# A change to a kernel

A Trainium2 kernel in raw Bass for eight cores. Each change is traced through the code before it is run; then its result is given, and at the end why.

## The inputs

From the reference program:

~~~python
kernel_name = 'mk_hybrid_d2_jaxref_r8_1127d9'
~~~

The reference program's inputs, by name, type and shape, before any split over the cores:

~~~text
L0_attn_a_resid_pre: float32 [8, 256, 256]
L0_attn_a_Wq: float32 [2048, 256]
L0_attn_a_Wk: float32 [2048, 256]
L0_attn_a_Wv: float32 [2048, 256]
L0_attn_a_Wo: float32 [256, 2048]
L0_attn_b_attn_norm_w: float32 [256]
L0_attn_b_Wq: float32 [256, 256]
L0_attn_b_Wk: float32 [256, 256]
L0_attn_b_Wv: float32 [256, 256]
L0_attn_b_Wg: float32 [256, 256]
L0_attn_b_Wo: float32 [256, 256]
L0_attn_b_conv_wq: float32 [256, 4]
L0_attn_b_conv_wk: float32 [256, 4]
L0_attn_b_conv_wv: float32 [256, 4]
L0_attn_b_gnorm_w: float32 [32]
L0_attn_b_mlp_norm_w: float32 [256]
L0_attn_b_W_gate: float32 [256, 704]
L0_attn_b_W_down: float32 [352, 256]
L0_ffn_router_w: float32 [16, 256]
L0_ffn_w_gate: float32 [16, 256, 176]
L0_ffn_w_up: float32 [16, 256, 176]
L0_ffn_w_down: float32 [16, 176, 256]
L0_ffn_sh_gate: float32 [256, 704]
L0_ffn_sh_up: float32 [256, 704]
L0_ffn_sh_down: float32 [704, 256]
L0_ffn_sh_gate_w: float32 [256, 1]
L1_attn_a_Wq: float32 [2048, 256]
L1_attn_a_Wk: float32 [2048, 256]
L1_attn_a_Wv: float32 [2048, 256]
L1_attn_a_Wg: float32 [2048, 256]
L1_attn_a_Wo: float32 [256, 2048]
L1_attn_a_Ws1: float32 [16, 256]
L1_attn_a_Ws2: float32 [1024, 16]
L1_attn_a_bs2: float32 [1024]
L1_attn_a_g_norm_weight: float32 [128]
L1_attn_b_norm_w: float32 [256]
L1_attn_b_select_proj_w: float32 [256, 256]
L1_attn_b_select_proj_b: float32 [256]
L1_attn_b_select_gate: float32 [256]
L1_attn_b_x_proj_w: float32 [384, 256]
L1_attn_b_dt_proj_w: float32 [256, 128]
L1_attn_b_dt_proj_b: float32 [256]
L1_attn_b_A_log: float32 [256, 128]
L1_attn_b_D_param: float32 [256]
L1_attn_b_out_proj_w: float32 [256, 256]
L1_ffn_gate_w: float32 [8, 256]
L1_ffn_w1: float32 [8, 176, 256]
L1_ffn_w2: float32 [8, 256, 176]
L1_ffn_w3: float32 [8, 176, 256]
L1_ffn_sw1: float32 [352, 256]
L1_ffn_sw2: float32 [256, 352]
L1_ffn_sw3: float32 [352, 256]
~~~

## The kernel

This version passes the check below. Parts that the changes do not touch are left out, as marked.

~~~python
from contextlib import ExitStack
import numpy as np
import concourse.bass as bass
from concourse import mybir
F32 = mybir.dt.float32
BF16 = mybir.dt.bfloat16
F32R = mybir.dt.float32r
ALU = mybir.AluOpType
ACT = mybir.ActivationFunctionType
AX = mybir.AxisListType.X
P = 128
CORES = 8
S, D = 256, 256
KC = D // P
CT = S // P
LN_EPS = 1e-5
CAUSAL = S + P
class Chain:
    def __init__(self, eng, sem):
        self.eng, self.sem, self.k = eng, sem, 0
    def mark(self, ins):
        ins.then_inc(self.sem, 1)
        self.k += 1
    def wait(self, carrier=None):
# ... lines 25 to 64 left out
class Shared:
    def __init__(self, nc, ctx, dram):
# ... lines 67 to 70 left out
        self.xT = sb("xT", [P, KC, S])
        self.bn = sb("bn", [P, CT, 6])
# ... lines 73 to 75 left out
        self.ident = sb("ident", [P, P])
        self.identb = sb("identb", [P, P], BF16)
        self.scratch, self.warm = sb("scratch", [P, 1]), sb("warm", [P, 1])
# ... lines 79 to 81 left out
        self.var_ready, self.rstd_ready, self.x_taken, self.normed, self.cleared = (
            ctx.enter_context(nc.semaphore(name)) for name in ("var_ready", "rstd_ready", "x_taken", "normed", "cleared"))
        self.norms = self.takes = self.clears = 0
        self.sems = [[]]
        self.chain = Chain(nc.vector, ctx.enter_context(nc.semaphore("own")))
# ... lines 87 to 101 left out
def dve_layer_norm(nc, sh, dve, chain, x, x_taken):
    if x is not None:
        for j in range(CT):
            chain.mark(nc.vector.bn_stats(sh.bn[:, j, :], x[:, j, :]))
    chain.wait(carrier=sh.scratch[:, :])
    for j in range(CT):
        chain.mark(nc.vector.bn_aggr(sh.moments[:, j, :], sh.bn[:, j, :]))
    chain.wait()
    nc.vector.tensor_scalar(sh.var_eps[:, :], sh.moments[:, :, 1], LN_EPS, None, ALU.add).then_inc(sh.var_ready, 1)
    if x_taken:
        dve.wait_ge(sh.x_taken, sh.takes)
    sh.norms += 1
    if sh.clears:
        dve.wait_ge(sh.cleared, sh.clears)
    dve.wait_ge(sh.rstd_ready, sh.norms)
    for j in range(CT):
        nc.vector.tensor_scalar(sh.xn[:, j, :], sh.x[:, j, :], sh.moments[:, j, 0:1], sh.rstd[:, j:j + 1],
                                ALU.subtract, ALU.mult).then_inc(sh.normed, 1)
def pe_residual(nc, sh, out):
    nc.tensor.matmul(out, sh.ident[:, :], sh.x[:, :, :], start=True, stop=False, skip_group_check=True)
def act_first_table(nc, sh):
    nc.scalar.activation(sh.warm[:, :], sh.minus_half[:, 0:1], ACT.Exp)
def act_finish(nc, sh, act, outs):
    act.wait_ge(sh.var_ready, sh.norms + 1)
    for x, out in outs:
        last = nc.scalar.activation(x, out, ACT.Copy)
    last.then_inc(sh.x_taken, 1)
    sh.takes += 1
# ... lines 130 to 133 left out
    nc.tensor.matmul(bank, highs[0], highs[1], start=start, stop=False, **kw)
    nc.tensor.matmul(bank, highs[0], lows[1], start=False, stop=False, **kw)
    return nc.tensor.matmul(bank, lows[0], highs[1], start=False, stop=stop, **kw)
# ... lines 137 to 139 left out
    for kc in range(KC):
# ... lines 141 to 146 left out
        for kc in range(KC):
# ... lines 148 to 150 left out
def pe_stay_busy(nc, sh, bank, products):
    source = sh.ident[:, :].rearrange("p (a t) -> p a t", a=1).broadcast_to([P, 4, P])
    for _ in range(products):
        nc.tensor.matmul(bank.rearrange(BANK4[len(bank.shape)], t=P), sh.ident[:, :], source, start=True, stop=True,
                         skip_group_check=True)
BANK4 = {2: "p (a t) -> p a t", 3: "p a (b t) -> p (a b) t"}
def load_stage(nc, sh, following):
    x_in, cleared = sh.sem("x_in"), sh.sem("ld_cleared")
    sh.ident_ready = sh.sem("ld_ident")
    block = sh.block
    @block.sync
    def _(sp):
# ... lines 163 to 165 left out
    def _(act):
# ... lines 167 to 169 left out
    def _(pool):
        nc.gpsimd.memset(sh.minus_half[:, :], -0.5).then_inc(cleared, 1)
        nc.gpsimd.memset(sh.ident[:, :], 0.0).then_inc(cleared, 1)
# ... lines 173 to 179 left out
    def _(dve):
# ... lines 181 to 188 left out
def l0_attention_block(nc, sh, loads, following):
# ... lines 190 to 205 left out
    with ExitStack() as ctx:
        sb = lambda name, shape, dt=F32: ctx.enter_context(nc.sbuf_tensor(f"a0_{name}", shape, dt))
        ps = lambda name, shape: ctx.enter_context(nc.psum_tensor(f"a0_{name}", shape, F32))
# ... lines 209 to 224 left out
        def _(sp):
# ... lines 226 to 233 left out
        def _(pe):
# ... lines 235 to 271 left out
            def values(h):
# ... lines 273 to 276 left out
                nc.tensor.matmul(zb[:, 0, :], v[:, h // 2 % 2, 0, h % 2, :], probsT[:, h % 2, 0:S], start=True, stop=False,
                                 skip_group_check=True)
                nc.tensor.matmul(zb[:, 0, P:S], v[:, h // 2 % 2, 1, h % 2, :], probsT[:, h % 2, S:CAUSAL], start=False, stop=True,
                                 skip_group_check=True).then_inc(z_done, 1)
# ... lines 281 to 316 left out
        def _(act):
            def high_qk(h):
# ... lines 319 to 321 left out
                nc.scalar.activation(w_h[:, h % SPLIT, 0:2, :], w[:, h % RING, 0:2, :], ACT.Copy).then_inc(qk_high, 1)
            def high_vo(h):
                if h >= SPLIT:
                    act.wait_ge(wo_done, h - SPLIT + 1)
                nc.scalar.activation(w_h[:, h % SPLIT, 2:4, :], w[:, h % RING, 2:4, :], ACT.Copy).then_inc(vo_high, 1)
            def take_qk(h):
# ... lines 328 to 330 left out
                nc.scalar.activation(q[:, h % 2, :], qkb[h % 2][:, 0, :], ACT.Copy, scale=SCALE).then_inc(q_ready, 1)
                nc.scalar.activation(k[:, h % 2, :], qkb[h % 2][:, 1, :], ACT.Copy).then_inc(k_ready, 1)
            def take_v(pair):
# ... lines 334 to 336 left out
                nc.scalar.activation(v[:, pair % 2, :, :, :], vb[pair % 2][:, :, :].rearrange("p j (a e) -> p j a e", a=2),
                                     ACT.Copy).then_inc(v_ready, 1)
# ... lines 339 to 348 left out
            for kc in range(KC):
                act.wait_ge(xT_banked, kc + 1)
                nc.scalar.activation(x_h[:, kc, :], qkb[kc][:, 0, :], ACT.Copy).then_inc(x_high, 1)
# ... lines 352 to 375 left out
        def _(pool):
# ... lines 377 to 398 left out
        def _(dve):
# ... lines 400 to 467 left out
def ffn_block(nc, sh, loads, following, table_next, tag, weights, experts, top, n_tiles, shared, gated):
# ... lines 469 to 471 left out
    BANKS, RING, SPLITS = 4, FFN_RING, 7
# ... lines 473 to 475 left out
    s = lambda name: sh.sem(f"{tag}_{name}")
# ... lines 477 to 484 left out
    with ExitStack() as ctx:
        sb = lambda name, shape, dt=F32: ctx.enter_context(nc.sbuf_tensor(f"{tag}_{name}", shape, dt))
        ps = lambda name, shape, dt=F32: ctx.enter_context(nc.psum_tensor(f"{tag}_{name}", shape, dt))
# ... lines 488 to 513 left out
        def _(sp):
# ... lines 515 to 526 left out
        def _(pe):
            def gate_up(t):
# ... lines 529 to 532 left out
                for a in range(2):
                    for kc in range(KC):
                        cols = slice((a * KC + kc) * P, (a * KC + kc + 1) * P)
# ... lines 536 to 544 left out
            def project(t):
# ... lines 546 to 549 left out
                for j in range(CT):
                    cols = slice(j * P, (j + 1) * P)
                    last = pe_three(nc, out[j][:, :], (hidden_h[:, t % HIDDEN, cols], w_h[:, t % SPLITS, GU:GU + D]),
                                    (hidden_l[:, t % HIDDEN, cols], w_l[:, t % SPLITS, GU:GU + D]),
                                    t in starts, t in ends, skip_group_check=True)
# ... lines 555 to 590 left out
        def _(act):
            def high(t):
# ... lines 593 to 595 left out
                nc.scalar.activation(w_h[:, t % SPLITS, :], w[:, t % RING, :], ACT.Copy).then_inc(w_high, 1)
# ... lines 597 to 601 left out
            def high_hidden(t):
# ... lines 603 to 605 left out
                nc.scalar.activation(hidden_h[:, t % HIDDEN, :], hidden(t), ACT.Copy).then_inc(hidden_high, 1)
# ... lines 607 to 609 left out
            nc.scalar.activation(sh.xT[:, 0, :], gu[0][:, 0, :], ACT.Copy).then_inc(xT_even, 1)
            nc.scalar.activation(x_h[:, 0, :], gu[0][:, 0, :], ACT.Copy).then_inc(x_high, 1)
            act.wait_ge(xT_odd, 1)
            nc.scalar.activation(x_h[:, 1, :], gu[1][:, 0, :], ACT.Copy).then_inc(x_high, 1)
# ... lines 614 to 616 left out
            nc.scalar.activation(exps[:, :, :], logit[:, :, :], ACT.Exp).then_inc(exps_done, 1)
# ... lines 618 to 638 left out
        def _(pool):
# ... lines 640 to 650 left out
        def _(dve):
# ... lines 652 to 701 left out
            nc.vector.tensor_copy(sh.xT[:, 1, :], gu[1][:, 0, :]).then_inc(xT_odd, 1)
# ... lines 703 to 720 left out
            for t in range(T):
# ... lines 722 to 725 left out
                if gated and t == SHARED - 1:
                    dve.wait_ge(down_done, SHARED)
                    for j in range(CT):
                        nc.vector.scalar_tensor_tensor(out=sh.x[:, j, :], in0=out[j][:, :], scalar=gate[:, j:j + 1],
                                                       in1=sh.x[:, j, :], op0=ALU.mult, op1=ALU.add).then_inc(shared_added, 1)
# ... lines 731 to 759 left out
    loads.cols, loads.cols_in = c(d["rt_cols"], [P, KC, 3 * RT_TAPS + 2])
# ... lines 761 to 769 left out
def retention_block(nc, sh, loads, following):
# ... lines 771 to 784 left out
    with ExitStack() as ctx:
        sb = lambda name, shape, dt=F32: ctx.enter_context(nc.sbuf_tensor(f"rt_{name}", shape, dt))
        ps = lambda name: ctx.enter_context(nc.psum_tensor(f"rt_{name}", [P, 2, 2 * S], F32))
        wqkvg, wo, w_gate, w_down = loads.wqkvg, loads.wo, loads.w_gate, loads.w_down
        swap, rope, decay, cols, gnw = loads.swap, loads.rope, loads.decay, loads.cols, loads.gnw
# ... lines 790 to 809 left out
        both = lambda bank: bank[:, :, 0:S]
        flat = lambda t: t.rearrange("p j e -> p (j e)")
        @block.sync
        def _(sp):
# ... lines 814 to 817 left out
        def _(pe):
# ... lines 819 to 862 left out
            def values(h):
                pe.wait_ge(a_ready, h + 1)
                m, i = divmod(h, HT)
                for kb in range(CT):
                    queries = (slice(0, S), slice(S, CAUSAL))[kb]
                    last = nc.tensor.matmul(E[:, m, kb * P:S], v[:, kb, m, i * P:(i + 1) * P], ad[:, h % 4, queries],
                                            start=i == 0 and kb == 0, stop=i == HT - 1 and kb == CT - 1,
                                            skip_group_check=True)
# ... lines 871 to 885 left out
            pe_stay_busy(nc, sh, E[:, 0, :], 6)
# ... lines 887 to 895 left out
            pe_stay_busy(nc, sh, E[:, 0, :], 3)
# ... lines 897 to 908 left out
            for j in range(CT):
                nc.tensor.matmul(E[:, j, 0:D], sh.ident[:, :], sh.x[:, j, :], start=True, stop=False, skip_group_check=True)
                nc.tensor.matmul(E[:, j, 0:D], sh.ident[:, :], hh[:, j, :], start=False, stop=False, skip_group_check=True)
            for t in range(MT):
                pe.wait_ge(hidden_ready, t + 1)
                for j in range(CT):
                    last = nc.tensor.matmul(E[:, j, 0:D], act_g[:, t, j * P:(j + 1) * P], w_down[:, t, :],
                                            start=False, stop=t == MT - 1, skip_group_check=True)
            last.then_inc(down_done, 1)
            pe_stay_busy(nc, sh, A[:, 0, :], 4)
        @block.scalar
        def _(act):
# ... lines 921 to 934 left out
            for kc in range(KC):
                last = nc.scalar.activation(sh.xT[:, kc, :], A[:, kc, 0:S], ACT.Copy, scale=cols[:, kc, 12:13])
            last.then_inc(xT_ready, 1)
            for a, bank in enumerate((Bk, C, E)):
                act.wait_ge(proj_done, a + 1)
                nc.scalar.activation(raw[:, a, :, TAPS - 1:TAPS - 1 + S], both(bank), ACT.Copy).then_inc(raw_ready, 1)
# ... lines 941 to 950 left out
            for m in range(KC):
                act.wait_ge(oT_done, m + 1)
                nc.scalar.activation(oT[:, m, :], E[:, m, 0:S], ACT.Copy).then_inc(oT_ready, 1)
# ... lines 954 to 956 left out
            nc.scalar.activation(featT[:, :, :], both(Bk), ACT.Copy).then_inc(turned_ready, 1)
# ... lines 958 to 960 left out
            for kc in range(KC):
                last = nc.scalar.activation(featT[:, kc, :], Bk[:, kc, 0:S], ACT.Copy, scale=cols[:, kc, 13:14])
# ... lines 963 to 967 left out
            act_finish(nc, sh, act, [(sh.x[:, :, :], both(E))])
        @block.gpsimd
        def _(pool):
# ... lines 971 to 976 left out
            for m in range(KC):
                for i in range(TAPS):
                    last = nc.gpsimd.tensor_scalar(taps[:, m, i, :], sh.ident[:, :], cols[:, m, 2 * TAPS + i:2 * TAPS + i + 1],
# ... lines 980 to 992 left out
        def _(dve):
            chain = sh.chain
            def mean_square(width, count):
                nc.vector.tensor_scalar(ms[:, 0:width], ms[:, 0:width] if width > CT else squares[:, :], 1.0 / count, EPS,
                                        ALU.mult, ALU.add).then_inc(ms_ready, 1)
# ... lines 998 to 1007 left out
            for a in range(2):
                dve.wait_ge(raw_ready, a + 1)
                for i in range(TAPS):
                    for m in range(KC):
                        tap = cols[:, m, a * TAPS + i:a * TAPS + i + 1]
# ... lines 1013 to 1015 left out
                        else:
                            ins = nc.vector.scalar_tensor_tensor(out=conv[:, a, m, :], in0=shifted, scalar=tap,
                                                                 in1=conv[:, a, m, :], op0=ALU.mult, op1=ALU.add)
                        if i < TAPS - 1:
                            chain.mark(ins)
# ... lines 1021 to 1023 left out
            for a, bank in enumerate((Bk, C)):
                dve.wait_ge(swap_done, a + 1)
                chain.link(nc.vector.tensor_tensor(sines[:, :, :], both(bank),
                                                   rope[:, 1, :].rearrange("p (a t) -> p a t", a=1).broadcast_to([P, KC, S]),
                                                   ALU.mult))
                dve.wait_ge(cosed, a + 1)
                nc.vector.tensor_tensor(flat(turned[:, a, :, :]), flat(turned[:, a, :, :]), flat(sines[:, :, :]),
                                        ALU.add).then_inc(rot_ready, 1)
# ... lines 1032 to 1038 left out
            chain.mark(nc.vector.tensor_tensor(gate[:, :, :], gate[:, :, :],
                                               gnw[:, :].rearrange("p (a e) -> p a e", a=1).broadcast_to([P, CT, D]), ALU.mult))
            dve.wait_ge(sq_done, 2)
            chain.link(nc.vector.tensor_reduce(ms[:, :], flat(square[:, :, :]).rearrange("p (g e) -> p g e", e=DK),
                                               AX, ALU.add))
# ... lines 1044 to 1046 left out
            nc.vector.tensor_tensor(
                flat(og[:, :, :]).rearrange("p (g e) -> p g e", e=DK), flat(og[:, :, :]).rearrange("p (g e) -> p g e", e=DK),
                rr[:, :].rearrange("p (g a) -> p g a", a=1).broadcast_to([P, CT * H, DK]), ALU.mult).then_inc(og_ready, 1)
            dve.wait_ge(wo_done, 1)
            nc.vector.tensor_tensor(hh[:, :, :], sh.xn[:, :, :], both(C), ALU.add).then_inc(h_ready, 1)
# ... lines 1052 to 1060 left out
            dve_layer_norm(nc, sh, dve, chain, both(E), True)
# ... lines 1062 to 1071 left out
def l1_attention_block(nc, sh, loads, following):
# ... lines 1073 to 1078 left out
    WV, WO, W_END = 2 * D, 4 * D, 5 * D
# ... lines 1080 to 1099 left out
    with ExitStack() as ctx:
        sb = lambda name, shape, dt=F32: ctx.enter_context(nc.sbuf_tensor(f"a1_{name}", shape, dt))
        ps = lambda name: ctx.enter_context(nc.psum_tensor(f"a1_{name}_bank", [P, 2 * S], F32))
# ... lines 1103 to 1138 left out
        def _(sp):
# ... lines 1140 to 1146 left out
        def _(pe):
            def project_qk(h):
# ... lines 1149 to 1151 left out
                for a_ in range(2):
                    for kc in range(KC):
                        cols = slice(a_ * D + kc * P, a_ * D + (kc + 1) * P)
                        last = pe_three(nc, pair[:, a_, :], (w_h[:, h % SPLIT, cols], x_h[:, kc, :]),
                                        (w_l[:, h % SPLIT, cols], x_l[:, kc, :]), kc == 0, kc == KC - 1)
                last.then_inc(qk_done, 1)
            def project_vg(h, j):
# ... lines 1159 to 1163 left out
                for kc in range(KC):
                    last = pe_three(nc, vg[:, j, :, :], (x_h[:, kc, tokens], both(w_h, kc)),
                                    (x_l[:, kc, tokens], both(w_l, kc)), kc == 0, kc == KC - 1,
                                    skip_group_check=True)
                if j == CT - 1:
                    last.then_inc(vg_done, 1)
            def slots(group, t):
                if group:
                    pe.wait_ge(ok_read, t + 1)
                for j in range(CT):
                    last = nc.tensor.matmul(slotb[:, j, :], low[:, j * P:(j + 1) * P],
                                            ws2[:, group * GROUP * M:(group + 1) * GROUP * M],
                                            start=True, stop=True, skip_group_check=True)
                last.then_inc(slot_done, 1)
            def slot_sums(h):
# ... lines 1179 to 1183 left out
                nc.tensor.matmul(sumb, masks[:, 1, 0:P], es(h), start=True, stop=False, skip_group_check=True)
                nc.tensor.matmul(sumb[:, 1, :], ones[:, :], es(h)[:, 0, :], start=False, stop=True,
                                 skip_group_check=True).then_inc(sum_done, 1)
            def turn_es(h):
                for j in range(CT):
                    last = nc.tensor.transpose(esTb[:, j * P:(j + 1) * P], es(h)[:, j, :], sh.ident[:, :])
                last.then_inc(esT_done, 1)
            def causal_products(bank, keys, queries):
                for kb in range(CT):
                    last = nc.tensor.matmul(bank[:, kb * S:kb * S + S - kb * P], keys[:, kb * P:(kb + 1) * P],
                                            queries[:, kb * P:S], start=True, stop=True, skip_group_check=True)
# ... lines 1195 to 1203 left out
            def ok_products(h):
# ... lines 1205 to 1207 left out
                for half in range(CT):
                    for kb in range(half + 1):
                        last = nc.tensor.matmul(okb[:, half, :], key_block(a, half, kb), es(h)[:, kb, :],
                                                start=kb == 0, stop=kb == half, skip_group_check=True)
                last.then_inc(ok_done, 1)
            def turn_w(h):
# ... lines 1214 to 1216 left out
                for j in range(CT):
                    last = nc.tensor.transpose(wTb[:, j * P:(j + 1) * P], slot_w[:, j, :], sh.ident[:, :])
# ... lines 1219 to 1222 left out
            def o_products(h):
# ... lines 1224 to 1227 left out
                for half in range(CT):
                    for kb in range(half + 1):
                        last = nc.tensor.matmul(o_bank[:, half * DH:(half + 1) * DH], key_block(w2, half, kb),
                                                v[:, h % 2, kb, :], start=kb == 0, stop=kb == half, skip_group_check=True)
                last.then_inc(o_done, 1)
            def turn_o(h):
# ... lines 1234 to 1236 left out
                for j in range(CT):
                    last = nc.tensor.transpose(oTb[:, j * P:(j + 1) * P], og[:, j, :], sh.ident[:, :])
                last.then_inc(oT_done, 1)
            def output(h):
                pe.wait_ge(oT_ready, h + 1)
                pe.wait_ge(wo_low, h + 1)
                for j in range(CT):
                    tokens = slice(j * P, (j + 1) * P)
                    last = pe_three(nc, out[:, j, :], (oT_h[:, tokens], wo_h[:, h % SPLIT, :]),
                                    (oT_l[:, tokens], wo_l[:, h % SPLIT, :]),
                                    False, h == H - 1, skip_group_check=True)
                last.then_inc(wo_done, 1)
            pe_normed_features(nc, sh, pe, (qk_bank, vg_bank), xT_banked)
            pe_residual(nc, sh, out)
# ... lines 1251 to 1254 left out
            for kc in range(KC):
                last = nc.tensor.matmul(o_bank[0:R, 0:S], ws1[:, kc, :], sh.xT[:, kc, :], start=kc == 0, stop=kc == KC - 1)
# ... lines 1257 to 1267 left out
            for t in range(H + 2):
# ... lines 1269 to 1272 left out
                if t == H + 1:
                    pe_stay_busy(nc, sh, vg_bank[:, :], 1)
                if 1 <= t <= H:
                    w2_products(t - 1)
                if t == H:
                    pe_stay_busy(nc, sh, vg_bank[:, :], 1)
# ... lines 1279 to 1291 left out
                if t in (H - 1, H):
                    pe.wait_ge(g_ready, H)
                    pe_stay_busy(nc, sh, vg_bank[:, :], 1)
# ... lines 1295 to 1299 left out
            pe_stay_busy(nc, sh, qk_bank[:, :], 3)
        @block.scalar
        def _(act):
            HALF = DH // 2
            def swap_qk(h):
# ... lines 1305 to 1307 left out
                nc.scalar.activation(swapped[0:HALF, h % 2, :, :], pair[HALF:DH, :, :], ACT.Copy)
                nc.scalar.activation(swapped[HALF:DH, h % 2, :, :], pair[0:HALF, :, :], ACT.Copy).then_inc(qk_swapped, 1)
            def take_v(h):
                act.wait_ge(vg_done, h + 1)
                nc.scalar.activation(v[:, h % 2, :, :], vg[:, :, 0, :], ACT.Copy).then_inc(v_ready, 1)
# ... lines 1313 to 1316 left out
            def exp_slots(group):
# ... lines 1318 to 1320 left out
                nc.scalar.activation(slot_es[:, group % 2, :, :], slot_in[:, :, :], ACT.Exp).then_inc(es_ready, 1)
            def take_esT(h):
                act.wait_ge(esT_done, h + 1)
                nc.scalar.activation(esT[:, h % 2, :], esTb, ACT.Copy).then_inc(esT_ready, 1)
            def high(h, part):
                cols = slice(part * WV, (part + 1) * WV)
# ... lines 1327 to 1329 left out
                nc.scalar.activation(w_h[:, h % SPLIT, cols], w[:, h % RING, cols], ACT.Copy).then_inc(w_high, 1)
            def softmax(h):
                act.wait_ge(shifted, h + 1)
                nc.scalar.activation(exps[:, :, :], ok[:, :, :], ACT.Exp).then_inc(exps_done, 1)
            def take_wT(h):
                act.wait_ge(wT_done, h + 1)
                nc.scalar.activation(wT[:, :], wTb, ACT.Copy).then_inc(wT_ready, 1)
# ... lines 1337 to 1344 left out
            def take_oT(h):
# ... lines 1346 to 1348 left out
                nc.scalar.activation(oT_h[:, :], oTb, ACT.Copy, scale=gn_half[:, 0:1]).then_inc(oT_high, 1)
            def high_wo(h):
                if h >= SPLIT:
                    act.wait_ge(wo_done, h - SPLIT + 1)
                nc.scalar.activation(wo_h[:, h % SPLIT, :], w[:, h % RING, WO:W_END], ACT.Copy).then_inc(wo_high, 1)
            act.wait_ge(sh.var_ready, sh.norms)
            high(0, 0)
            for kc, bank in enumerate((qk_bank, vg_bank)):
                act.wait_ge(xT_banked, kc + 1)
                nc.scalar.activation(x_h[:, kc, :], bank[:, 0:S], ACT.Copy).then_inc(x_high, 1)
            for kc, bank in enumerate((qk_bank, vg_bank)):
                act.wait_ge(x_low, kc + 1)
                nc.scalar.activation(sh.xT[:, kc, :], bank[:, 0:S], ACT.Copy).then_inc(xT_ready, 1)
# ... lines 1362 to 1365 left out
            nc.scalar.activation(low[0:R, :], o_bank[0:R, 0:S], ACT.Copy).then_inc(low_ready, 1)
# ... lines 1367 to 1399 left out
            act_finish(nc, sh, act, [(sh.x[:, :, :], out)])
        @block.gpsimd
        def _(pool):
# ... lines 1403 to 1406 left out
            def rotate(h):
                pool.wait_ge(qk_swapped, h + 1)
                nc.gpsimd.tensor_tensor(swapped[:, h % 2, :, :], swapped[:, h % 2, :, :],
                                        rope[:, 1, :].rearrange("p (a t) -> p a t", a=1).broadcast_to([P, 2, S]),
# ... lines 1411 to 1414 left out
            def low_w(h, part):
                cols = slice(part * WV, (part + 1) * WV)
                pool.wait_ge(w_high, 2 * h + part + 1)
                pool_low(nc, w[:, h % RING, cols], w_h[:, h % SPLIT, cols], w_l[:, h % SPLIT, cols]).then_inc(w_low, 1)
# ... lines 1419 to 1442 left out
        def _(dve):
            chain = sh.chain
            def wide(v_, n_):
                return v_.rearrange("p (j a) -> p j a", a=1).broadcast_to([P, CT, n_])
            def cos_qk(h):
# ... lines 1448 to 1450 left out
                nc.vector.tensor_tensor(cosed[:, h % 2, :, :], pair,
                                        rope[:, 0, :].rearrange("p (a t) -> p a t", a=1).broadcast_to([P, 2, S]),
                                        ALU.mult).then_inc(qk_cosed, 1)
            def sum_qk(h):
                dve.wait_ge(qk_cosed, h + 1)
                dve.wait_ge(qk_sined, h + 1)
                nc.vector.tensor_tensor(qk[:, h % 2, :, :], cosed[:, h % 2, :, :], swapped[:, h % 2, :, :], ALU.add).then_inc(qk_ready, 1)
            def take_g(h):
# ... lines 1459 to 1461 left out
                nc.vector.scalar_tensor_tensor(out=gate[:, h % 2, :, :], in0=tanh[:, :, :],
                                               scalar=1.0, in1=vg[:, :, 1, :], op0=ALU.add, op1=ALU.mult).then_inc(g_ready, 1)
# ... lines 1464 to 1482 left out
            def slot_weights(h):
                dve.wait_ge(exps_done, h + 1)
                chain.link(nc.vector.tensor_reduce(total[:, :], exps[:, :, :], AX, ALU.add))
                chain.mark(nc.vector.reciprocal(inv[:, :], total[:, :]))
                chain.link(nc.vector.tensor_tensor(exps[:, :, :], exps[:, :, :], enz[:, :, :], ALU.mult))
                nc.vector.tensor_tensor(slot_w[:, :, :], exps[:, :, :], wide(inv[:, :], M), ALU.mult).then_inc(w_ready, 1)
            def mean_square(h):
                dve.wait_ge(squares_done, h + 1)
                nc.vector.tensor_scalar(ms[:, :], squares[:, :], 1.0 / DH, EPS, ALU.mult, ALU.add).then_inc(ms_ready, 1)
# ... lines 1492 to 1539 left out
            dve_layer_norm(nc, sh, dve, chain, out, True)
SS_STATES, SS_GROUPS, SS_ROWS = 128, 4, 32
SS_PARTS = 3
def ssm_loads(sh):
    d, loads = sh.dram, Loads(sh.block_inputs)
    c = loads.constant
    loads.cols, loads.cols_in = c(d["ss_cols"], [P, KC, 5])
# ... lines 1547 to 1552 left out
    loads.w_out, loads.w_out_in = c(d["ss_w_out"], [P, KC, D])
    return loads
def ssm_block(nc, sh, loads, following):
    NS, G, RN, PARTS = SS_STATES, SS_GROUPS, SS_ROWS, SS_PARTS
    ROWS = PARTS * RN
    PAIRS = NS // 2
    DEEP, SLOTS, BANKS, CROWS = 4, 2, 2, 6
    LAG = 3
    by_turning = lambda k: k >= 4 and k % 3 != 0
    direct = [k for k in range(PAIRS) if not by_turning(k)]
    products = lambda k: sum(j <= k for j in direct)
    turns = lambda k: k + 1 - products(k)
    EPS, FAR, LEAST = 1e-6, 1e25, 1e-22
    s = lambda name: sh.sem(f"ss_{name}")
    a_exp, a_ready, bias_ready = s("a_exp"), s("a_ready"), s("bias_ready")
    sq_done, ms_ready, r_ready, normed = s("sq_done"), s("ms_ready"), s("r_ready"), s("normed")
    turned, xT_ready, hsT_ready = s("turned"), s("xT_ready"), s("hsT_ready")
    select_done, mask_ready, xg_ready = s("select_done"), s("mask_ready"), s("xg_ready")
    proj_done, delta_ready, dt_done = s("proj_done"), s("delta_ready"), s("dt_done")
# ... lines 1572 to 1578 stand in the diff
    b_spread, decay_ready = s("b_spread"), s("decay_ready")
    bT_done, bT_ready, uT_done, uT_ready = s("bT_done"), s("bT_ready"), s("uT_done"), s("uT_ready")
    scaled, dbu_turned = s("scaled"), s("dbu_turned")
    dbu_ready, state_ready, hc_ready, last_hc, added = (
        s("dbu_ready"), s("state_ready"), s("hc_ready"), s("last_hc"), s("added"))
    y_ready, proj_out = s("y_ready"), s("proj_out")
    with ExitStack() as ctx:
        sb = lambda name, shape, dt=F32: ctx.enter_context(nc.sbuf_tensor(f"ss_{name}", shape, dt))
        ps = lambda name: ctx.enter_context(nc.psum_tensor(f"ss_{name}", [P, 2, S], F32))
        w_sel, w_delta, w_bc, w_dt, w_out = loads.w_sel, loads.w_delta, loads.w_bc, loads.w_dt, loads.w_out
        onehot, cols, a_log = loads.onehot, loads.cols, loads.a_log
        a_neg = sb("a_neg", [P, KC, NS])
        gated_bias, warm = sb("gated_bias", [P, KC]), sb("warm", [P, KC])
# ... lines 1592 to 1594 left out
        hsT, mask, xg, yT = (sb(n, [P, KC, S]) for n in ("hsT", "mask", "xg", "yT"))
# ... lines 1596 to 1601 left out
        uT, bT = sb("uT", [P, CT, D]), sb("bT", [P, CT, NS])
        scaled_u = sb("scaled_u", [P, 2, 2, CT, D])
        decay, state, hc = (sb(n, [P, DEEP, 2, KC, S]) for n in ("decay", "state", "hc"))
        crow = sb("crow", [P, CROWS, 2, S])
        dbu = [ctx.enter_context(nc.psum_tensor(f"ss_dbu{i}", [P, 2, KC, S], F32)) for i in range(SLOTS)]
        b_rows, spare, y = [ps(f"b_rows{i}") for i in range(BANKS)], ps("spare"), ps("y")
        flat = lambda t: t.rearrange("p k t -> p (k t)")
        selected, step, x_turned, hs_turned = dbu[1][:, 1, :, :], dbu[0][:, 1, :, :], dbu[0], dbu[1][:, 0, :, :]
        u_turned, b_turned = dbu[1][:, 0, :, :], dbu[1][:, 1, 0, :].rearrange("p (h n) -> p h n", h=CT)
        UNITS = [(b_rows[0], 0, 0), (b_rows[1], 1, 0), (y, 0, 2), (spare, 1, 2)]
        block = sh.block
        @block.sync
        def _(sp):
# ... lines 1615 to 1617 left out
            for c in range(2):
                sp.wait_ge(c_taken, c + 1)
                sp.dma_start(c_rows[2 * RN * c:2 * RN * (c + 1), :].rearrange("(g r) t -> r g t", r=RN),
                             c_source[:, 2 * c:2 * c + 2, :]).then_inc(c_stored[c], 16)
            for k in range(PAIRS):
                sp.wait_ge(c_stored[2 * k // (2 * RN)], 16)
                if k >= CROWS:
                    sp.wait_ge(hc_ready, k - CROWS + 1)
                sp.dma_start(crow[:, k % CROWS, :, :],
                             c_rows[2 * k:2 * k + 2, :].rearrange("(a i) t -> a i t", a=1).broadcast_to([P, 2, S])
                             ).then_inc(crow_in[k % CROWS], 16)
        @block.tensor
        def _(pe):
            sh.wait_normed(pe)
            pe_stay_busy(nc, sh, spare[:, :, :], 2)
            pe.wait_ge(normed, 1)
            pe_features(nc, normal, sh.ident, (x_turned[:, 0, 0, :], x_turned[:, 1, 0, :]), turned)
            pe_features(nc, sh.xn, sh.ident, (hs_turned[:, 0, :], hs_turned[:, 1, :]), turned)
            pe.wait_ge(xT_ready, 1)
            pe.wait_ge(*loads.w_sel_in)
            for m in range(KC):
                for kc in range(KC):
                    last = nc.tensor.matmul(selected[:, m, :], w_sel[:, kc, m * P:(m + 1) * P], sh.xT[:, kc, :],
                                            start=kc == 0, stop=kc == KC - 1, skip_group_check=True)
            last.then_inc(select_done, 1)
            pe_stay_busy(nc, sh, spare[:, :, :], 2)
            def project_rows(unit):
                bank, bc, g0 = UNITS[unit]
                for g in range(2):
                    for kc in range(KC):
                        last = nc.tensor.matmul(bank[0:ROWS, g, :], w_bc[:, kc, bc * G + g0 + g, :], xg[:, kc, :],
                                                start=kc == 0, stop=kc == KC - 1, skip_group_check=True)
# ... lines 1650 to 1657 left out
            for m in range(KC):
                last = nc.tensor.matmul(step[:, m, :], w_dt[:, m * P:(m + 1) * P], delta[:, :], start=True, stop=True,
                                        skip_group_check=True)
# ... lines 1661 to 1664 left out
            project_rows(2)
            project_rows(3)
            pe.wait_ge(mask_ready, 1)
            for half in range(CT):
                for kc in range(KC):
                    last = nc.tensor.matmul(b_turned[:, half, :].rearrange("p (g r) -> p g r", g=G),
                                            xg[:, kc, half * P:(half + 1) * P], w_bc[:, kc, 0:G, 0:RN],
# ... lines 1672 to 1681 stand in the diff
                for half in range(CT):
                    for kc in range(KC):
                        last = nc.tensor.transpose(u_turned[:, half, kc * P:(kc + 1) * P], u[:, kc, half * P:(half + 1) * P],
                                                   sh.ident[:, :])
                last.then_inc(uT_done, 1)
            def turn(k):
                pe.wait_ge(scaled, turns(k))
                pe.wait_ge(state_ready, k - SLOTS + 1)
                if turns(k) == 1:
                    pe.wait_ge(bT_ready, 1)
                    pe.wait_ge(uT_ready, 1)
                for i in range(2):
                    for kc in range(KC):
                        for half in range(CT):
                            last = nc.tensor.transpose(dbu[k % SLOTS][:, i, kc, half * P:(half + 1) * P],
                                                       scaled_u[:, turns(k) % 2, i, half, kc * P:(kc + 1) * P], sh.ident[:, :])
                last.then_inc(dbu_turned, 1)
# ... lines 1699 to 1704 stand in the diff
                    g, r = divmod(2 * k + i, RN)
                    last = nc.tensor.matmul(b_rows[n % BANKS][:, i, :], onehot[:, r, :], packed[:, g, :],
# ... lines 1707 to 1718 stand in the diff
                                                skip_group_check=True)
                last.then_inc(added, 1)
            spread_b(0)
            turn_u()
            for k in range(PAIRS):
                if k + 1 in direct:
                    spread_b(direct.index(k + 1))
                if by_turning(k):
# ... lines 1727 to 1744 stand in the diff
            for j in range(CT):
                last = nc.scalar.activation(square[:, j, :], sh.xn[:, j, :], ACT.Square, accum_out=squares[:, j:j + 1])
            last.then_inc(sq_done, 1)
            act.wait_ge(*loads.a_log_in)
            nc.scalar.activation(flat(a_neg[:, :, :]), flat(a_log[:, :, :]), ACT.Exp).then_inc(a_exp, 1)
            act.wait_ge(bias_ready, 1)
            act.wait_ge(turned, KC)
            for kc in range(KC):
                last = nc.scalar.activation(sh.xT[:, kc, :], x_turned[:, kc, 0, :], ACT.Copy, scale=cols[:, kc, 0:1])
            last.then_inc(xT_ready, 1)
            act.wait_ge(select_done, 1)
            for m in range(KC):
                last = nc.scalar.activation(mask[:, m, :], selected[:, m, :], ACT.Sigmoid, scale=cols[:, m, 2:3],
                                            bias=gated_bias[:, m:m + 1])
            last.then_inc(mask_ready, 1)
            act.wait_ge(proj_done, 1)
            nc.scalar.activation(delta[:, :], y[:, 0, :], ACT.Copy).then_inc(delta_ready, 1)
            nc.scalar.activation(warm[:, :], gated_bias[:, :], ACT.Exp)
            def high(b):
                bank, _, g0 = UNITS[2 * b]
                act.wait_ge(bc_done, 2 * b + 1)
                nc.scalar.activation(packed[:, g0:g0 + 2, :], bank[0:ROWS, :, :], ACT.Copy).then_inc(high_ready, 1)
            def mid(b):
                g0 = UNITS[2 * b][2]
                act.wait_ge(rest_ready, b + 1)
                for part in range(1, PARTS):
                    mine = (slice(RN * part, RN * (part + 1)), slice(g0, g0 + 2))
                    last = nc.scalar.activation(packed[mine], rest[mine], ACT.Copy)
                last.then_inc(mid_ready, 1)
            def take_c(c):
                bank, _, g0 = UNITS[2 * c + 1]
                act.wait_ge(bc_done, 2 * c + 2)
                nc.scalar.activation(c_source[:, g0:g0 + 2, :], bank[0:RN, :, :], ACT.Copy).then_inc(c_taken, 1)
            act.wait_ge(dt_in, KC)
            nc.scalar.activation(flat(mask[:, :, :]), flat(z[:, :, :]), ACT.Tanh, scale=0.5).then_inc(dt_tanh, 1)
            act.wait_ge(dt_neg, 1)
            nc.scalar.activation(flat(e[:, :, :]), flat(e[:, :, :]), ACT.Exp).then_inc(dt_exp, 1)
# ... lines 1782 to 1792 stand in the diff
                if k >= DEEP:
                    act.wait_ge(state_ready, k - DEEP + 1)
                for i in range(2):
                    for m in range(KC):
                        last = nc.scalar.activation(decay[:, k % DEEP, i, m, :], dt[:, m, :], ACT.Exp,
                                                    scale=a_neg[:, m, 2 * k + i:2 * k + i + 1])
                last.then_inc(decay_ready, 1)
            def take_u():
                act.wait_ge(uT_done, 1)
                nc.scalar.activation(uT[:, :, :], u_turned, ACT.Copy).then_inc(uT_ready, 1)
            def scale(k):
                if turns(k) == 1:
                    act.wait_ge(uT_ready, 1)
                    act.wait_ge(bT_ready, 1)
                if turns(k) > 2:
                    act.wait_ge(dbu_turned, turns(k) - 2)
                for i in range(2):
                    for half in range(CT):
                        last = nc.scalar.activation(scaled_u[:, turns(k) % 2, i, half, :], uT[:, half, :], ACT.Copy,
# ... lines 1812 to 1822 stand in the diff
                    high(1)
# ... lines 1824 to 1836 stand in the diff
                    pool.wait_ge(added, k - DEEP + 1)
                nc.gpsimd.tensor_tensor(hc[:, i, 0:n, :, :], state[:, i, 0:n, :, :],
                                        crow[:, k % CROWS, 0:n, :].rearrange("p (i a) t -> p i a t", a=1).broadcast_to([P, n, KC, S]),
                                        ALU.mult).then_inc(hc_ready, 1)
            pool_rstd(nc, sh, pool)
        @block.vector
        def _(dve):
            chain = sh.chain
            link = chain.link
            dve.wait_ge(sq_done, 1)
            nc.vector.tensor_scalar(ms[:, :], squares[:, :], 1.0 / D, EPS, ALU.mult, ALU.add).then_inc(ms_ready, 1)
            dve.wait_ge(*loads.cols_in)
            nc.vector.tensor_tensor(gated_bias[:, :], cols[:, :, 1], cols[:, :, 2], ALU.mult).then_inc(bias_ready, 1)
# ... lines 1850 to 1856 left out
            nc.vector.tensor_copy(hsT[:, :, :], hs_turned).then_inc(hsT_ready, 1)
            dve.wait_ge(mask_ready, 1)
            dve.wait_ge(xT_ready, 1)
            nc.vector.tensor_tensor(flat(xg[:, :, :]), flat(mask[:, :, :]), flat(sh.xT[:, :, :]), ALU.mult).then_inc(xg_ready, 1)
            def rest_rows(b):
                bank, _, g0 = UNITS[2 * b]
                dve.wait_ge(high_ready, b + 1)
                nc.vector.tensor_tensor(rest[:, g0:g0 + 2, :], bank[0:ROWS, :, :], packed[:, g0:g0 + 2, :],
                                        ALU.subtract).then_inc(rest_ready, 1)
# ... lines 1866 to 1872 left out
            for m in range(KC):
                nc.vector.tensor_scalar(z[:, m, :], step[:, m, :], cols[:, m, 3:4], None, ALU.add).then_inc(dt_in, 1)
            dve.wait_ge(dt_in, KC)
            nc.vector.scalar_tensor_tensor(out=flat(e[:, :, :]), in0=flat(z[:, :, :]), scalar=-1.0, in1=flat(z[:, :, :]),
                                           op0=ALU.mult, op1=ALU.min).then_inc(dt_neg, 1)
            dve.wait_ge(dt_tanh, 1)
            chain.mark(nc.vector.scalar_tensor_tensor(out=flat(mask[:, :, :]), in0=flat(mask[:, :, :]), scalar=-1.0,
                                                      in1=flat(mask[:, :, :]), op0=ALU.mult, op1=ALU.min))
# ... lines 1881 to 1891 stand in the diff
            chain.wait()
            link(nc.vector.scalar_tensor_tensor(out=flat(dt[:, :, :]), in0=flat(z[:, :, :]), scalar=0.0,
                                                in1=flat(low[:, :, :]), op0=ALU.max, op1=ALU.add))
            nc.vector.tensor_tensor(flat(u[:, :, :]), flat(dt[:, :, :]), flat(xg[:, :, :]), ALU.mult).then_inc(u_ready, 1)
            dve.wait_ge(u_ready, 1)
# ... lines 1897 to 1903 stand in the diff
                if k >= SLOTS:
                    dve.wait_ge(state_ready, k - SLOTS + 1)
                dve.wait_ge(b_spread, products(k))
                nc.vector.tensor_tensor(
                    dbu[k % SLOTS][:, :, :, :],
                    u[:, :, :].rearrange("p (a k) t -> p a k t", a=1).broadcast_to([P, 2, KC, S]),
                    b_rows[(products(k) - 1) % BANKS][:, :, :].rearrange("p (i a) t -> p i a t", a=1).broadcast_to([P, 2, KC, S]),
                    ALU.mult).then_inc(dbu_ready, 1)
            def scan(k):
                i = k % DEEP
                dve.wait_ge(decay_ready, k + 1)
                if by_turning(k):
                    dve.wait_ge(dbu_turned, turns(k))
                else:
                    dve.wait_ge(dbu_ready, products(k))
                if k >= DEEP:
                    dve.wait_ge(hc_ready, k - DEEP + 1)
                nc.vector.tensor_tensor_scan(state[:, i, :, :, :].rearrange("p i k t -> p (i k t)"),
                                             decay[:, i, :, :, :].rearrange("p i k t -> p (i k t)"),
                                             dbu[k % SLOTS][:, :, :, :].rearrange("p i k t -> p (i k t)"),
                                             0.0, ALU.mult, ALU.add).then_inc(state_ready, 1)
# ... lines 1925 to 1933 stand in the diff
                    rest_rows(1)
                if k == 4:
                    last_rows(1)
            i = (PAIRS - 1) % DEEP
# ... lines 1938 to 1952 stand in the diff
    return np.where(key[None, :] > query, np.float32(-1e33), key[None, :].astype(np.float32)).astype(np.float32)
def head_rows(w, heads):
    return w.reshape(heads, P, KC, P).transpose(0, 3, 2, 1).reshape(heads, P, KC * P)
def head_out(w, heads):
    return w.reshape(D, heads, P).transpose(1, 2, 0)
def pack_rest(i):
    out = {}
# ... lines 1960 to 1989 left out
    out["ss_w_bc"] = np.broadcast_to(groups, (P, KC, 2 * SS_GROUPS, SS_PARTS, SS_ROWS)).reshape(
# ... lines 1991 to 1994 left out
    out["ss_onehot"] = np.broadcast_to(hot[:, :, None], (96, 32, P)).astype(mybir.dt.np(BF16))
    out["a1_gn"] = g["g_norm_weight"].reshape(P, 1)
    return out
def rope_table(width):
# ... lines 1999 to 2002 left out
    one = np.stack([np.concatenate([cos, cos]), np.concatenate([-sin, sin])], 1)
    return np.tile(one, (P // width, 1, 1)).astype(np.float32)
# ... lines 2005 to 2045 left out
def program(nc, d):
    with ExitStack() as ctx:
        sh = Shared(nc, ctx, d)
# ... lines 2049 to 2068 left out
        def _(sp):
# ... lines 2070 to 2083 left out
~~~

## The check

Each version is built for the chip and then run in the instruction-level simulator with its race detector on. The run must end, and the outputs must be finite and agree with the reference within bounds. A version can fail by a data race, a semaphore race, a deadlock, NaN or inf, wrong values, a read of memory that it has not written, or a refusal by the build. The simulator fills memory that was never written with NaN and refuses most reads of bytes that still belong to an earlier tile.

## Change 1, to the kernel above

~~~diff
--- before.py
+++ after.py
@@ -1572,7 +1572,7 @@
     dt_in, dt_neg, dt_tanh, dt_exp, dt_sum, dt_ln = (
         s("dt_in"), s("dt_neg"), s("dt_tanh"), s("dt_exp"), s("dt_sum"), s("dt_ln"))
     dt_ready, u_ready = s("dt_ready"), s("u_ready")
-    warmed, c_taken = s("warmed"), s("c_taken")
+    c_taken = s("c_taken")
     c_stored, crow_in = [s(f"c_stored{i}") for i in range(2)], [s(f"crow{i}_in") for i in range(CROWS)]
     bc_done, high_ready, rest_ready, mid_ready, packed_ready = (
         s("bc_done"), s("high_ready"), s("rest_ready"), s("mid_ready"), s("packed_ready"))
@@ -1672,10 +1672,6 @@
                                             start=kc == 0, stop=kc == KC - 1, skip_group_check=True)
             last.then_inc(bT_done, 1)
             pe.wait_ge(hsT_ready, 1)
-            for _ in range(2):
-                last = nc.tensor.matmul(dbu[1][:, 0, :, :], sh.ident[:, :], sh.xT[:, :, :], start=True, stop=True,
-                                        skip_group_check=True)
-            last.then_inc(warmed, 1)
             pe.wait_ge(*loads.onehot_in)
             pe.wait_ge(u_ready, 1)
             def turn_u():
@@ -1699,6 +1695,8 @@
             def spread_b(n):
                 k = direct[n]
                 pe.wait_ge(packed_ready, 1 if 2 * k < 2 * RN else 2)
+                if n == 1:
+                    pe.wait_ge(c_taken, 1)
                 if n >= BANKS:
                     pe.wait_ge(dbu_ready, n - BANKS + 1)
                 for i in range(2):
@@ -1707,12 +1705,12 @@
                                             start=True, stop=True, skip_group_check=True)
                 last.then_inc(b_spread, 1)
             def add(k):
-                pe.wait_ge(hc_ready, k + 1)
-                if k == PAIRS - 1:
-                    pe.wait_ge(last_hc, 1)
+                pe.wait_ge(hc_ready, min(k + 1, PAIRS - 1))
                 if k == 0:
                     pe.wait_ge(rest_ready, 2)
                 for i in range(2):
+                    if k == PAIRS - 1:
+                        pe.wait_ge(last_hc, i + 1)
                     for m in range(KC):
                         last = nc.tensor.matmul(y[:, m, :], sh.ident[:, :], hc[:, k % DEEP, i, m, :],
                                                 start=k == 0 and i == 0 and m == 0, stop=k == PAIRS - 1 and i == 1,
@@ -1727,18 +1725,21 @@
                     turn(k)
                 if k >= LAG:
                     add(k - LAG)
-            for k in range(PAIRS - LAG, PAIRS):
+            for k in range(PAIRS - LAG, PAIRS - 1):
                 add(k)
             pe.wait_ge(dbu_ready, len(direct))
-            pe_residual(nc, sh, b_rows[0][:, :, :])
-            pe.wait_ge(y_ready, 1)
+            for j in range(CT):
+                nc.tensor.matmul(b_rows[j][:, 0, :], sh.ident[:, :], sh.x[:, j, :], start=True, stop=False, skip_group_check=True)
+            add(PAIRS - 1)
             pe.wait_ge(*loads.w_out_in)
-            for j in range(CT):
-                for kc in range(KC):
-                    last = nc.tensor.matmul(b_rows[0][:, j, :], yT[:, kc, j * P:(j + 1) * P], w_out[:, kc, :],
+            for kc in range(KC):
+                pe.wait_ge(y_ready, kc + 1)
+                for j in range(CT):
+                    last = nc.tensor.matmul(b_rows[j][:, 0, :], yT[:, kc, j * P:(j + 1) * P], w_out[:, kc, :],
                                             start=False, stop=kc == KC - 1, skip_group_check=True)
-            last.then_inc(proj_out, 1)
-            pe_stay_busy(nc, sh, spare[:, :, :], 4)
+                    if kc == KC - 1:
+                        last.then_inc(proj_out, 1)
+            pe_stay_busy(nc, sh, spare[:, :, :], 3)
         @block.scalar
         def _(act):
             sh.wait_normed(act)
@@ -1782,11 +1783,9 @@
             high(0)
             act.wait_ge(dt_sum, 1)
             nc.scalar.activation(flat(low[:, :, :]), flat(w1[:, :, :]), ACT.Ln).then_inc(dt_ln, 1)
+            nc.scalar.activation(warm[:, :], gated_bias[:, :], ACT.Exp)
+            mid(0)
             take_c(0)
-            mid(0)
-            take_c(1)
-            act.wait_ge(bT_done, 1)
-            nc.scalar.activation(bT[:, :, :], b_turned, ACT.Copy).then_inc(bT_ready, 1)
             act.wait_ge(dt_ready, 1)
             act.wait_ge(a_ready, 1)
             def decays(k):
@@ -1812,11 +1811,15 @@
                                                     scale=bT[:, half, 2 * k + i:2 * k + i + 1])
                 last.then_inc(scaled, 1)
             decays(0)
+            act.wait_ge(bT_done, 1)
+            nc.scalar.activation(bT[:, :, :], b_turned, ACT.Copy).then_inc(bT_ready, 1)
             for k in range(PAIRS):
+                if k == 0:
+                    take_u()
                 if k + 1 < PAIRS:
                     decays(k + 1)
                 if k == 0:
-                    take_u()
+                    take_c(1)
                 if by_turning(k + 2) and k + 2 < PAIRS:
                     scale(k + 2)
                 if k == 0:
@@ -1824,13 +1827,15 @@
                 if k == 2:
                     mid(1)
             act_first_table(nc, sh)
-            act_finish(nc, sh, act, [(sh.x[:, :, :], b_rows[0][:, :, :])])
+            act_finish(nc, sh, act, [(sh.x[:, j, :], b_rows[j][:, 0, :]) for j in range(CT)])
         @block.gpsimd
         def _(pool):
             pool.wait_ge(ms_ready, 1)
             nc.gpsimd.tensor_tensor(rr[:, :], ms[:, :], sh.minus_half[:, 0:CT], ALU.pow).then_inc(r_ready, 1)
             for k in range(PAIRS):
-                i, n = k % DEEP, 2 if k < PAIRS - 1 else 1
+                i, n = k % DEEP, 2 if k < PAIRS - 1 else 0
+                if not n:
+                    continue
                 pool.wait_ge(state_ready, k + 1)
                 pool.wait_ge(crow_in[k % CROWS], 16 * (k // CROWS + 1))
                 if k >= DEEP:
@@ -1881,11 +1886,11 @@
             dve.wait_ge(dt_exp, 1)
             nc.vector.tensor_scalar(flat(w1[:, :, :]), flat(e[:, :, :]), 1.0, None, ALU.add).then_inc(dt_sum, 1)
             dve.wait_ge(dt_sum, 1)
+            rest_rows(0)
             link(nc.vector.scalar_tensor_tensor(out=flat(e[:, :, :]), in0=flat(w1[:, :, :]), scalar=-1.0,
                                                 in1=flat(e[:, :, :]), op0=ALU.add, op1=ALU.subtract))
             link(nc.vector.scalar_tensor_tensor(out=flat(e[:, :, :]), in0=flat(mask[:, :, :]), scalar=-1.0,
                                                 in1=flat(e[:, :, :]), op0=ALU.add, op1=ALU.mult))
-            rest_rows(0)
             dve.wait_ge(dt_ln, 1)
             chain.mark(nc.vector.scalar_tensor_tensor(out=flat(low[:, :, :]), in0=flat(e[:, :, :]), scalar=0.5,
                                                       in1=flat(low[:, :, :]), op0=ALU.mult, op1=ALU.add))
@@ -1897,7 +1902,7 @@
             nc.vector.memset(dt[:, :, 0:1], FAR).then_inc(dt_ready, 1)
             def product(k):
                 if k == 0:
-                    dve.wait_ge(warmed, 1)
+                    dve.wait_ge(dt_in, KC)
                 if k == 1:
                     dve.wait_ge(bT_ready, 1)
                     dve.wait_ge(uT_ready, 1)
@@ -1925,9 +1930,11 @@
             last_rows(0)
             product(0)
             for k in range(PAIRS):
-                if k + 1 in direct and not by_turning(k):
+                if k and k + 1 in direct and not by_turning(k):
                     product(k + 1)
                 scan(k)
+                if k == 0:
+                    product(1)
                 if k + 2 in direct and by_turning(k + 1):
                     product(k + 2)
                 if k == 1:
@@ -1938,15 +1945,18 @@
             dve.wait_ge(state_ready, PAIRS)
             dve.wait_ge(crow_in[(PAIRS - 1) % CROWS], 16 * ((PAIRS - 1) // CROWS + 1))
             dve.wait_ge(added, PAIRS - DEEP)
-            nc.vector.tensor_tensor(hc[:, i, 1, :, :], state[:, i, 1, :, :],
-                                    crow[:, (PAIRS - 1) % CROWS, 1:2, :].broadcast_to([P, KC, S]), ALU.mult).then_inc(last_hc, 1)
+            for one in range(2):
+                nc.vector.tensor_tensor(hc[:, i, one, :, :], state[:, i, one, :, :],
+                                        crow[:, (PAIRS - 1) % CROWS, one:one + 1, :].broadcast_to([P, KC, S]),
+                                        ALU.mult).then_inc(last_hc, 1)
             dve.wait_ge(added, PAIRS)
             for m in range(KC):
-                last = nc.vector.scalar_tensor_tensor(out=yT[:, m, :], in0=hsT[:, m, :], scalar=cols[:, m, 4:5],
-                                                      in1=y[:, m, :], op0=ALU.mult, op1=ALU.add)
-            last.then_inc(y_ready, 1)
-            dve.wait_ge(proj_out, 1)
-            dve_layer_norm(nc, sh, dve, chain, b_rows[0][:, :, :], True)
+                nc.vector.scalar_tensor_tensor(out=yT[:, m, :], in0=hsT[:, m, :], scalar=cols[:, m, 4:5],
+                                               in1=y[:, m, :], op0=ALU.mult, op1=ALU.add).then_inc(y_ready, 1)
+            for j in range(CT):
+                dve.wait_ge(proj_out, j + 1)
+                chain.mark(nc.vector.bn_stats(sh.bn[:, j, :], b_rows[j][:, 0, :]))
+            dve_layer_norm(nc, sh, dve, chain, None, True)
 def alibi_keys():
     key = np.concatenate([np.arange(P), np.arange(S)])
     query = np.arange(P)[:, None] + np.concatenate([np.zeros(P), np.full(S, P)])[None, :]
~~~

### Trace

1. The hunks, in the diff's order.
- `warmed` loses its semaphore, its two matmuls into `dbu[1][:, 0]` and its `then_inc`.
- `spread_b` gains a `c_taken` wait at n = 1.
- `add` waits on `hc_ready` capped at 63 and on `last_hc` per i.
- PE tail: the residual and output projection move from `b_rows[0]` alone to `b_rows[0]` and `b_rows[1]`. `add(63)` comes after the residual; `y_ready` and `proj_out` now count to 2; the stay-busy count drops from 4 to 3.
- ACT: a second `warm` Exp, `mid(0)` before `take_c(0)`, the `bT` copy after `decays(0)`, `take_u` before `decays(1)`, `take_c(1)` inside k = 0, and `act_finish` over two banks.
- Pool skips k = 63.
- DVE: `rest_rows(0)` comes earlier, `product(0)` waits on `dt_in`, `product(1)` follows `scan(0)`, `last_hc` is raised twice, `y_ready` per m, `bn_stats` per bank.

2. Bank map. Each `dbu` is 2·2·256·4 = 4096 B, two banks: `dbu[0]` takes two, `dbu[1]` two, `b_rows` two, `spare` one, `y` one. That is eight in all. `step` is the second half of `dbu[0]`, `u_turned` and `hs_turned` the first half of `dbu[1]`, `b_turned` and `selected` its second half.

3. Without `warmed`, can `product(0)` write `dbu[0]` too early? Earlier users are `x_turned`, read by ACT before `xT_ready`, on which DVE has waited, and `step`, read by DVE itself in the `z` additions that raise `dt_in`. `dve.wait_ge(dt_in, KC)` covers those reads. PE writes nothing into `dbu[0]` between `step` and `turn(4)`, and `turn(4)` waits for `state_ready` 3. Closed.

4. Does `turn_u` lose anything when the warm matmuls go? It writes the first half of `dbu[1]`, which DVE read for `hsT`; `pe.wait_ge(hsT_ready, 1)` remains, and `u_ready` remains. ACT may read `b_turned` at the same time, but that is the other bank.

5. `spread_b(1)` writes `b_rows[1]`, which `take_c(0)` reads on ACT. The new `pe.wait_ge(c_taken, 1)` orders them; only ACT raises `c_taken`, in order. `spread_b(0)` writes `b_rows[0]` under `packed_ready` 1. The body of `last_rows` is left out and unchanged. The moved `rest_rows(0)` still precedes it on DVE.

6. Could the start deadlock?
- ACT: `high(0)`, `dt_sum`, Ln, `warm`, `mid(0)` (needs `rest_ready` 1), `take_c(0)`, `dt_ready`, `decays(0)`, `bT_done`, `take_u`, `decays(1)`, `take_c(1)`, `high(1)`.
- DVE: after `dt_sum` it needs `high_ready` 1, which ACT issued before its own `dt_sum` wait. Then come `dt_ln`, `u_ready`, `dt_ready`, `last_rows(0)`, `product(0)`.
- PE: `bT_done` precedes its `u_ready` wait. `spread_b(0)` needs `packed_ready` 1, then `turn_u` gives `uT_done`, then `spread_b(1)` needs `c_taken` 1.
- DVE `scan(0)` needs `decay_ready` 1, which comes before ACT's `bT_done` wait. `product(1)` needs `bT_ready`, `uT_ready` and `b_spread` 2, all reachable.
No cycle.

7. `take_c(1)` is late. SP waits for `c_taken` 2 before any `crow` load, so pool k = 0 waits on it. ACT reaches `take_c(1)` with only `uT_done` and `bc_done` 4 needed, neither dependent on `hc_ready`. The first `hc_ready` consumers on DVE and PE are `scan(4)` and `add(0)`, both later. `take_c(1)` reads `spare`; the next printed PE write there is the stay-busy at the end, ordered through `c_taken`, the `crow` loads and `hc_ready`.

8. `rest_rows(1)` at DVE k = 1 needs `high_ready` 2 from ACT k = 0. `mid(1)` at ACT k = 2 needs `rest_ready` 2. `add(0)` at PE k = 3 overwrites `y` after `rest_ready` 2, hence after both readers. Order holds.

9. DVE product order: k = 0 does `scan(0)` then `product(1)`; k = 1 does `product(2)`, k = 2 `product(3)`, k = 4 `product(6)` after the scan, k = 61 `product(63)`. No index is skipped or repeated. `dbu_ready` ends at 4 + 20 = 24 = `len(direct)`.

10. `product(1)` overwrites both banks of `dbu[1]`. `bT_ready` and `uT_ready` follow ACT's reads of them, and both waits are kept for k = 1. `scale(4)` keeps its own waits on the two before reading `bT` and `uT`.

11. The second `warm` write: is it unordered with the first? The first precedes ACT's Tanh and Exp; `dt_exp` leads DVE to `dt_sum`, and ACT waits for `dt_sum` before the second. The Trainium skill gives ScalarE a strict FIFO queue, so the chain through `dt_exp` covers the earlier write.

12. Moved `rest_rows(0)`: the two `link` steps on `e` still follow `dt_sum`. `rest` and `packed` are not operands of those steps. Its input bank is read by ACT's `high(0)` first, ordered by `high_ready`.

13. Last pair. Pool raises `hc_ready` 63 times, and `min(64, 63)` = 63 matches. SP's last wait is 63 − 6 + 1 = 58; `scan(63)` waits for 60. Neither needs 64. DVE writes `hc` slot 3 after `added` 60, that is after `add(59)` read it. `crow` slot 3 has received k = 3, 9, …, 63: 11 loads, 176, as waited. `crow[:, 3, one:one+1, :]` is [P, 1, S], broadcast to [P, 2, 256], legal on DVE. PE reads i = 0 at `last_hc` 1 and i = 1 at 2, the same bytes DVE has completed.

14. Does the tail circle? DVE needs `added` 60; `add(61)` and `add(62)` need pool only; the residual needs `dbu_ready` 24, raised before `scan(63)`. `add(63)` then brings `added` to 64, DVE raises `y_ready` 1 and 2, PE finishes. No.

15. Values of the tail. Each `b_rows[j]` gets a `start=True` identity product with `sh.x[:, j, :]`, then `yT[:, kc, j*P…]` times `w_out[:, kc]` for kc 0, 1 with `start=False`. The Trainium skill says a `first_mm` clears one whole bank; the two groups have separate banks, so interleaving j inside kc loses nothing. `add(63)` uses `y`, a third bank.

16. Bank conflict at the end? `proj_out` 1 follows the last write into `b_rows[0]`; DVE reads it while PE writes `b_rows[1]`, another bank. `proj_out` 2 gates the second read. The PE stay-busy uses `spare`. During kc = 0, DVE reads `y` for m = 1 while PE writes only `b_rows`.

17. `bn_stats` results: both are marked, and `dve_layer_norm(None)` starts with `chain.wait` before `bn_aggr`. `act_finish` waits for `var_ready`, hence after both reads and both projections, then writes `sh.x`; PE's residual read of `sh.x` precedes `proj_out` in matmul order. The last Copy raises `x_taken`. The next stage's PE start, which could touch `b_rows[1]`'s bank, is left out; a stage gated by `wait_normed` as this one is comes after `x_taken`.

18. Weighing: every moved read has an ordering line, counts match, and no cycle appears. The riskiest new access is `spread_b(1)` over `take_c(0)`'s bank, closed by `pe.wait_ge(c_taken, 1)`. The residual doubt is the unseen start of the next stage. The forecast is a pass.

Verdict before the run: it passes the check (chance of passing: 86 in 100).

### Result

The version passed the check.

## Why change 1 passed

A near version failed with a data race:

~~~text
PsumBankConflict: PSUM bank conflict (core 0): PE WRITE(ss_b_rows1) and the earlier Activation READ(ss_b_rows1) both use PSUM bank 5, partitions 0-31, and nothing orders them: the earlier instruction is Activation instruction #596 and engine PE is only synchronized with Activation instructions through #595.
Prior Instruction I-8876 : ACT Activation wait:S[ss_bc_done]>=2 out=[dt.float32@ss_c_source_set:[[1024, 32], [1, 512]]] in=[dt.float32@ss_b_rows1_set:[[512, 32], [1, 512]], 0, 1, 0] func=ActivationFunctionType.Copy  update:S[ss_c_taken]++1
[cut]
~~~

From that version to this one:

~~~diff
--- before.py
+++ after.py
@@ -1696,4 +1696,6 @@
                 k = direct[n]
                 pe.wait_ge(packed_ready, 1 if 2 * k < 2 * RN else 2)
+                if n == 1:
+                    pe.wait_ge(c_taken, 1)
                 if n >= BANKS:
                     pe.wait_ge(dbu_ready, n - BANKS + 1)
~~~

The easiest place to break is the second `b_rows` bank. In this version `mid(0)` stands before `take_c(0)` on ACT, so `take_c(0)` may still be reading `b_rows[1]` when PE reaches `spread_b(1)`, which writes that bank. `pe.wait_ge(packed_ready, 1 if 2 * k < 2 * RN else 2)` does not wait for that copy, and `if n >= BANKS` adds nothing at n = 1. The line that orders the pair is `pe.wait_ge(c_taken, 1)` under `if n == 1:`.

The near version differs only by those two lines. Its message names the pair: a PE write to `ss_b_rows1` and the earlier Activation read I-8876, which waits for `ss_bc_done` 2 and raises `ss_c_taken`. PE was synchronized with Activation only through #595, and the read is #596.

The deciding rule is in the message and in the skill page on PSUM: two engines on one bank and quadrant must be ordered. That page says the chip does not arbitrate such a collision. In the earlier kernel `take_c(0)` stood before `mid(0)`. That this order carried the ordering through `packed_ready` is likely; the lines raising it are left out.

The other moved accesses keep an order too: `product(0)` behind `dt_in`, and the tail behind `last_hc`, `y_ready` and `proj_out`.

The trace in hindsight. The forecast was right. Step 5 decided it: it named `spread_b(1)` against `take_c(0)` on `b_rows[1]` and the `c_taken` wait, the very pair in the near version's message. Recounted: 24 direct products (0 to 3, then 20 multiples of 3 from 6 to 63), 63 `hc_ready` increments, and 11 loads of `crow` slot 3, giving 176, all hold.

Steps 5 and 6 lean on `last_rows`, whose body is left out, and step 17 on the next stage's unseen start. The pass settles both for the simulator only; a run on the chip is not run.

To carry over. When copies out of PSUM are reordered on one engine, check each later writer of those banks for a wait that covers the moved copy, directly or through a chain of waits, since a wait reached through a neighbouring copy may no longer cover it.
